# A change to a kernel

A Trainium2 kernel in raw Bass. Each change is traced through the code before it is run; then its result is given, and at the end why.

## The inputs

From the reference program:

~~~python
kernel_name = 'mk_conv_preact_d2_conv_nchw256_r4_df77d2'
~~~

The reference program's inputs, by name, type and shape:

~~~text
x: float32 [8, 64, 16, 16]
L0_conv_in_proj_w: float32 [324, 64]
L0_conv_conv_w: float32 [128, 4]
L0_conv_conv_b: float32 [128]
L0_conv_dt_bias: float32 [4]
L0_conv_A_log: float32 [4]
L0_conv_D: float32 [4]
L0_conv_norm_w: float32 [64]
L0_conv_out_proj_w: float32 [64, 128]
L0_conv_se_w1: float32 [16, 64]
L0_conv_se_b1: float32 [16]
L0_conv_se_w2: float32 [64, 16]
L0_conv_se_b2: float32 [64]
L1_conv_bn1_g: float32 [64]
L1_conv_bn1_b: float32 [64]
L1_conv_bn1_m: float32 [64]
L1_conv_bn1_v: float32 [64]
L1_conv_conv1_w: float32 [64, 64, 3, 3]
L1_conv_bn2_g: float32 [64]
L1_conv_bn2_b: float32 [64]
L1_conv_bn2_m: float32 [64]
L1_conv_bn2_v: float32 [64]
L1_conv_conv2_w: float32 [64, 64, 3, 3]
L1_conv_threshold: float32 [1]
~~~

## The kernel

This version passes the check below. Parts that the changes do not touch are left out, as marked.

~~~python
from contextlib import ExitStack
import numpy as np
import concourse.bass as bass
from concourse import mybir
ALU = mybir.AluOpType
ACT = mybir.ActivationFunctionType
AX = mybir.AxisListType
F32 = mybir.dt.float32
BF16 = mybir.dt.bfloat16
P = 128
BATCH, CH, SIDE = 8, 64, 16
TOK = SIDE * SIDE
HALF_B = BATCH // 2
COLS = HALF_B * TOK
BANK = 512
HEADS, HDIM, NST, TAPS = 4, 16, 32, 4
CHUNK = 64
TILES = BATCH * TOK // P
IH = TILES * HEADS
PSIDE = SIDE + 2
W33 = 9 * CH
PARTS = 3
GRP = 16
GROUPS = IH // GRP
SELK = 2 * PARTS * GRP
EPS = 1e-5
MAGIC = 1.5 * 2.0 ** 23
LEVELS = 255.0
_z = (1 + np.cos(np.pi * (np.arange(64) + 0.5) / 64)) / 18
_s = np.sqrt(_z)
SERIES = [float(c) for c in np.polyfit(_z, np.arctanh(_s) / _s, 6)]
V_CWX, V_CBX = 0, 4
V_CWB, V_CBB = 5, 9
V_CWC, V_CBC = 10, 14
V_D, V_NW = 15, 16
# ... lines 36 to 38 left out
V_TH = 27
V_DTB, V_ALOG = 28, 32
V_PAIR = 36
V_N = 36 + P
K_ID, K_HALF, K_ROW, K_ES, K_EM, K_DELTA, K_SEL = 0, 128, 256, 320, 448, 480, 544
K_N = 576
A_XS, A_B, A_C, A_DT, A_Z = 0, 128, 384, 640, 648
A_N = 776
B_Z0, B_X0, B_O1, B_O2, B_F1, B_F2 = 0, 128, 256, 384, 512, 544
B_N = 672
def build(nc, x, wa, wb, vec, cst, c1n, c1t, c2t, out):
    with ExitStack() as ctx:
        def sb(name, shape, dt=F32):
            return ctx.enter_context(nc.sbuf_tensor(name, shape, dt))
        def sem(name):
            return ctx.enter_context(nc.semaphore(name))
        x_sb = sb("x_sb", [P, HALF_B, TOK])
        wa_sb = sb("wa_sb", [P, A_N])
        wb_sb = sb("wb_sb", [P, B_N])
        vc = sb("vc", [P, V_N])
# ... lines 59 to 62 left out
        ident = cs[:, K_ID:K_ID + P]
# ... lines 64 to 118 left out
        ms = sb("ms", [P, TILES])
        sd = sb("sd", [P, TILES])
# ... lines 121 to 123 left out
        on = sb("on", [P, TILES, CH])
        wo2 = sb("wo2", [P, P])
# ... lines 126 to 139 left out
        h1 = sb("h1", [P, HALF_B, PSIDE, PSIDE], BF16)
        h2 = sb("h2", [P, HALF_B, PSIDE, PSIDE], BF16)
        o_sb = sb("o_sb", [P, HALF_B, TOK])
        preload = sb("preload", [P, 1])
        wk1 = sb("wk1", [P, 9, 2, CH], BF16)
        wk2 = sb("wk2", [P, 9, 2, CH], BF16)
# ... lines 146 to 151 left out
        ps = ctx.enter_context(nc.psum_tensor("ps", [P, 8, BANK], F32))
        XS, BB, CB, DTB, ZB, STAT, WARM = (0, 1), 2, 3, 4, (5, 6), 7, 6
        SPREAD, XTB = (2, 3), (0, 1)
        GB, BTB = (5, 6), 7
        Z0B, X0B = (5, 7), (6, 4)
        SB, YA, YI, OUT_T, SSQ, PO = (2, 3), (0, 1), (5, 6), (5, 6), (2, 3), (4, 7)
        SE, C1, C2 = (0, 1), (2, 3), (5, 6, 2)
        ld_x0, ld_x1, ld_wa, ld_vec, ld_cst, ld_wb = (sem(n) for n in ("ld_x0", "ld_x1", "ld_wa", "ld_vec", "ld_cst", "ld_wb"))
# ... lines 160 to 162 left out
        zero_bf, zero_dam, zero_m_dve, zero_mm, zero_xdz, zero_h, zero_c, zero_conv = (
            sem(n) for n in ("zero_bf", "zero_dam", "zero_m_dve", "zero_mm", "zero_xdz", "zero_h", "zero_c", "zero_conv"))
# ... lines 165 to 167 left out
        xs_proj, b_proj, c_proj, dt_proj, z_proj, z0_proj, x0_proj = (
            sem(n) for n in ("xs_proj", "b_proj", "c_proj", "dt_proj", "z_proj", "z0_proj", "x0_proj"))
# ... lines 170 to 173 left out
        row_ready, rows_sb, prow_ready, emr_ready, pt_ready, pt_sb = (
            sem(n) for n in ("row_ready", "rows_sb", "prow_ready", "emr_ready", "pt_ready", "pt_sb"))
        spread, scanned = sem("spread"), sem("scanned")
        silu_z, gate_sb, gated0 = sem("silu_z"), sem("gate_sb"), sem("gated0")
        g_ready, g_sb, m_dve, m_pool = sem("g_ready"), sem("g_sb"), sem("m_dve"), sem("m_pool")
        xt_ready, bt_ready, bt_sb, xd_ready, x2_ready = (
            sem(n) for n in ("xt_ready", "bt_ready", "bt_sb", "xd_ready", "x2_ready"))
        s_ready, h_ready, hb_dve, hb_act, yi_ready, yp_ready, ya_ready = (
            sem(n) for n in ("s_ready", "h_ready", "hb_dve", "hb_act", "yi_ready", "yp_ready", "ya_ready"))
        yg_ready, ysq_ready, out_t, ssq_ready, ms_ready, sd_ready, on_ready, o_ready = (
            sem(n) for n in ("yg_ready", "ysq_ready", "out_t", "ssq_ready", "ms_ready", "sd_ready", "on_ready", "o_ready"))
        g0_sum, osum_ready = sem("g0_sum"), sem("osum_ready")
        s4_ready, f1_ready, f1_sb, f2_ready, sg_ready, x1_ready = (
            sem(n) for n in ("s4_ready", "f1_ready", "f1_sb", "f2_ready", "sg_ready", "x1_ready"))
        relu1, h1_ready, conv1, relu2, h2_ready, conv2, o_done = (
            sem(n) for n in ("relu1", "h1_ready", "conv1", "relu2", "h2_ready", "conv2", "o_done"))
        a4_ready, aw_ready, w_mm, w_dve, w_act = (sem(n) for n in ("a4_ready", "aw_ready", "w_mm", "w_dve", "w_act"))
        std_ready, w_norm, w_int, wq_ready, bn_ready, norm_w_ready = (
            sem(n) for n in ("std_ready", "w_norm", "w_int", "wq_ready", "bn_ready", "norm_w_ready"))
        block = ctx.enter_context(nc.Block())
        tiles = [(j, b, k) for j in range(2) for b in range(2) for k in range(2)]
        def tile(j, b, k, h=0):
            return 8 * j + 4 * b + 2 * k + h
        def wide(ap, n):
            return ap.unsqueeze(2).broadcast_to([ap.shape[0], ap.shape[1], n])
        @block.sync
        def _(sp):
            sp.dma_start(x_sb[:, 0:2, :], x[:, 0:2, :]).then_inc(ld_x0, 16)
            sp.dma_start(vc[:, :], vec).then_inc(ld_vec, 16)
            sp.dma_start(wa_sb[:, :], wa).then_inc(ld_wa, 16)
            sp.dma_start(w2t[:, :], c2t).then_inc(ld_w2t, 16)
            sp.dma_start(w1t[:, :], c1t).then_inc(ld_w1t, 16)
            for m, bs in enumerate((slice(0, 2), slice(2, 3), slice(3, 4))):
                sp.wait_ge(o_done, m + 1)
                sp.dma_start(out[:, bs, :], o_sb[:, bs, :]).then_inc(st_out, 16)
            sp.wait_ge(st_out, 48)
        @block.tensor
        def _(pe):
            mul = nc.tensor.matmul
            def pair_stats(bank, col, turn):
                o = ps[:, bank, col:col + 2 * HALF_B].rearrange("p (b e) -> p b e", e=2)
                pe.wait_ge(mv_ready, turn)
                mul(o, pair, mv[:, :, :], start=True, stop=False)
                pe.wait_ge(msq_ready, turn)
                mul(o[:, :, 1], pair, msq[:, :], start=False, stop=True).then_inc(gm_ready, 1)
            def keep_warm(count, bank=WARM):
                for _ in range(count):
                    mul(ps[:, bank, :], zbf[:, 0:P], zbf[:, :], start=True, stop=True)
            pe.wait_ge(zero_bf, 1)
            keep_warm(10)
            pe.wait_ge(ld_vec, 16)
            pair_stats(STAT, 0, 1)
            keep_warm(8)
            pe.wait_ge(ld_wa, 16)
            for j in range(2):
# ... lines 229 to 240 left out
            pe.wait_ge(ld_cst, 16)
            nc.tensor.transpose(ps[0:1, STAT, 8:8 + CH], aw[0:CH, 1:2], ident[0:CH, 0:CH])
            mul(ps[:, STAT, 0:1], pair, aw[:, 0:1], start=True, stop=True).then_inc(w_mm, 1)
            for m in range(2):
# ... lines 245 to 256 left out
            mul(ps[:, STAT, 96:99], half_ones, sc[:, 8:11], start=True, stop=True).then_inc(w_mm, 1)
            keep_warm(4)
            for m in range(2):
                mul(ps[:, ZB[m], :], wa_sb[:, A_Z:A_Z + P], u[:, 2 * m:2 * m + 2, :], start=True, stop=True).then_inc(z_proj, 1)
# ... lines 261 to 269 left out
            def spread_rows(g):
                if g >= 2:
                    pe.wait_ge(scanned, g - 1)
                for e in range(8):
                    grp, at = divmod(8 * g + e, GRP)
                    last = mul(ps[:, SPREAD[g % 2], CHUNK * e:CHUNK * e + CHUNK], sel[:, at, :], rows3[:, grp, :],
                               start=True, stop=True)
                last.then_inc(spread, 1)
            def inner_products(b, c):
                k, c2 = divmod(c, 2)
                return mul(ps[64 * c2:64 * c2 + 64, GB[b], 256 * k:256 * k + 256], bc[:, b, CHUNK * c:CHUNK * c + CHUNK],
                           cblk[:, b, c, :, :], start=True, stop=True)
            def x_to_tokens(j):
                pe.wait_ge(x_silu, 2 - j)
                for b in range(2):
                    for k in range(2):
                        col = P * (2 * b + k)
                        last = nc.tensor.transpose(ps[:, XTB[j], col:col + P], xc[:, 2 * j + b, P * k:P * k + P], ident)
                last.then_inc(xt_ready, 1)
            pe.wait_ge(rows_sb, 1)
# ... lines 290 to 296 left out
                    start=True, stop=True)
            pe.wait_ge(emr_ready, 1)
            mul(ps[:, DTB, 448:480], cs[:, K_ES:K_ES + P], emr[:, :], start=True, stop=True).then_inc(pt_ready, 1)
            spread_rows(2)
            pe.wait_ge(w_dve, 3)
            mul(ps[:, STAT, 112:114], half_ones, sc[:, 16:18], start=True, stop=True).then_inc(w_mm, 1)
            spread_rows(3)
            for part in range(4):
                spread_rows(part + 4)
                if part == 0:
                    pe.wait_ge(silu_z, 2)
                    pe.wait_ge(c_silu, 4)
                    pe.wait_ge(b_silu, 1)
                b, c = divmod(2 * part, 4)
                inner_products(b, c)
                inner_products(b, c + 1).then_inc(g_ready, 1)
                if part == 1:
                    x_to_tokens(1)
            x_to_tokens(0)
            pe.wait_ge(w_dve, 4)
            for b in range(2):
                for k in range(2):
                    last = nc.tensor.transpose(ps[:, BTB, P * (2 * b + k):P * (2 * b + k) + P], bc[:, b, P * k:P * k + P], ident)
            last.then_inc(bt_ready, 1)
            pe.wait_ge(ld_wb, 16)
            pe.wait_ge(g_sb, 4)
            for m in range(2):
                if m == 1:
                    pe.wait_ge(bt_sb, 1)
                    pe.wait_ge(pt_sb, 2)
                mul(ps[:, Z0B[m], :], wb_sb[:, B_Z0:B_Z0 + P], u[:, 2 * m:2 * m + 2, :], start=True, stop=True).then_inc(z0_proj, 1)
                mul(ps[:, X0B[m], :], wb_sb[:, B_X0:B_X0 + P], u[:, 2 * m:2 * m + 2, :], start=True, stop=True).then_inc(x0_proj, 1)
            pe.wait_ge(scanned, 8)
            pe.wait_ge(bt_sb, 1)
            pe.wait_ge(x2_ready, 2)
            for c in range(3):
                k, c2 = divmod(c, 2)
                for b in range(2):
                    for q in range(4):
                        i = tile(q % 2, b, k, q // 2)
                        col = (k * 2 + b) * CH
                        last = mul(ps[32 * q:32 * q + 32, SB[c2], col:col + CH], bt[64 * c2:64 * c2 + 64, 2 * b + k, q, :],
                                   x2[64 * c2:64 * c2 + 64, i, :, :], start=True, stop=True, tile_position=(64 * c2, 32 * q))
            last.then_inc(s_ready, 1)
            def inside(j, b):
                for k in range(2):
                    for e in range(2):
                        for h in range(2):
                            for pr in range(2):
                                q0 = 64 * h + 32 * pr
                                i, head = tile(j, b, k, h), 2 * pr + e
                                col = P * (2 * b + k)
                                mul(ps[q0:q0 + 32, YA[j], col:col + P], xdz[:, i, head, :, :], mm[:, i, head, :, :],
                                    start=(b, k, e) == (0, 0, 0), stop=False)
            pe.wait_ge(xd_ready, 4)
            pe.wait_ge(m_dve, 1)
            pe.wait_ge(m_pool, 1)
            inside(0, 0)
            pe.wait_ge(m_dve, 2)
            pe.wait_ge(m_pool, 2)
            inside(0, 1)
            pe.wait_ge(gate_sb, 2)
            pe.wait_ge(hb_dve, 2)
            pe.wait_ge(hb_act, 2)
            pe.wait_ge(c_silu, 5)
            for j in range(2):
                for b in range(2):
                    for c in range(4):
                        k, c2 = divmod(c, 2)
                        col = P * (2 * b + k)
                        o = ps[64 * c2:64 * c2 + 64, YI[j], col:col + P]
                        if c == 0:
                            last = mul(o, zbf[:, 0:CHUNK], zbf[:, 0:P], start=True, stop=True)
                        else:
                            last = mul(o, csilu[:, b, CHUNK * c:CHUNK * c + CHUNK], hblk[:, c - 1, b, j, :, :], start=True, stop=True)
                last.then_inc(yi_ready, 1)
            def from_states(j):
                pe.wait_ge(yp_ready, j + 1)
                for b in range(2):
                    for k in range(2):
                        col = P * (2 * b + k)
                        i = tile(j, b, k)
                        last = mul(ps[:, YA[j], col:col + P], yp[:, i:i + 2, :].rearrange("p h e -> p (h e)"), ident,
                                   start=False, stop=(b, k) == (1, 1))
                last.then_inc(ya_ready, 1)
            pe.wait_ge(m_dve, 3)
            pe.wait_ge(m_pool, 3)
            inside(1, 0)
            from_states(0)
            pe.wait_ge(m_dve, 4)
            pe.wait_ge(m_pool, 4)
            inside(1, 1)
            pe.wait_ge(h_ready, 1)
            from_states(1)
            pe.wait_ge(gated0, 2)
            for m in range(2):
                mul(ps[:, PO[m], :], wb_sb[:, B_O1:B_O1 + P], g0[:, BANK * m:BANK * m + BANK], start=True, stop=False)
            pe.wait_ge(norm_w_ready, 1)
            pe.wait_ge(h_ready, 1)
            for j in range(2):
                pe.wait_ge(yp_ready, 2)
                pe.wait_ge(ysq_ready, j + 1)
                for t in range(4):
                    at = slice(BANK * j + P * t, BANK * j + P * t + P)
                    last = mul(ps[:, SSQ[j], P * t:P * t + P], ysq[:, at], half_ones, start=True, stop=True)
                last.then_inc(ssq_ready, 1)
                for t in range(4):
                    at = slice(BANK * j + P * t, BANK * j + P * t + P)
                    last = mul(ps[:, OUT_T[j], P * t:P * t + P], yg[:, at], wo2[:, :], start=True, stop=True)
                last.then_inc(out_t, 1)
            for j in range(2):
                pe.wait_ge(on_ready, j + 1)
                pe.wait_ge(yg_ready, 2)
                pe.wait_ge(g0_sum, 1)
                mul(ps[:, SE[j], 16:18], wb_sb[:, B_O1:B_O1 + P], g0s[:, 2 * j:2 * j + 2], start=True, stop=False)
                for b in range(2):
                    for k in range(2):
                        i = tile(j, b, k)
                        last = mul(ps[:, SE[j], 16 + b:17 + b], on[:, i:i + 2, :].rearrange("p h e -> p (h e)"), ones[:, :],
                                   start=False, stop=(b, k) == (1, 1))
                last.then_inc(osum_ready, 1)
                for t in range(4):
                    i = 8 * j + 2 * t
                    last = mul(ps[:, PO[j], P * t:P * t + P], on[:, i:i + 2, :].rearrange("p h e -> p (h e)"), ident,
                               start=False, stop=(t == 3))
                last.then_inc(o_ready, 1)
            keep_warm(4)
            pe.wait_ge(s4_ready, 1)
            mul(ps[0:32, SE[0], 0:4], wb_sb[:, B_F1:B_F1 + 32], s4[:, :], start=True, stop=True).then_inc(f1_ready, 1)
            keep_warm(1)
            pe.wait_ge(f1_sb, 1)
            mul(ps[:, SE[1], 0:4], wb_sb[0:32, B_F2:B_F2 + P], f1[:, :], start=True, stop=True).then_inc(f2_ready, 1)
            keep_warm(15)
            pair_stats(SE[0], 8, 2)
            keep_warm(15)
            def conv(o, wk, src, bs):
                for tap in range(9):
                    dy, dx = divmod(tap, 3)
                    last = mul(o, wk[:, tap, :, :], src[:, bs, dy:dy + SIDE, dx:dx + SIDE], start=(tap == 0), stop=(tap == 8))
                return last
            pe.wait_ge(wq_ready, 2)
            for m in range(2):
                pe.wait_ge(h1_ready, m + 1)
                conv(ps[:, C1[m], :], wk1, h1, slice(2 * m, 2 * m + 2)).then_inc(conv1, 1)
            pe.wait_ge(wq_ready, 4)
            pe.wait_ge(h2_ready, 1)
            conv(ps[:, C2[0], :], wk2, h2, slice(0, 2)).then_inc(conv2, 1)
            pe.wait_ge(h2_ready, 2)
            for b in (2, 3):
                conv(ps[:, C2[b - 1], 0:TOK], wk2, h2, slice(b, b + 1)).then_inc(conv2, 1)
        @block.scalar
        def _(act):
            go = nc.scalar.activation
            act.dma_start(x_sb[:, 2:4, :], x[:, 2:4, :]).then_inc(ld_x1, 16)
            act.dma_start(w1n[:, :], c1n).then_inc(ld_w1n, 16)
            act.dma_start(cs[:, :], cst).then_inc(ld_cst, 16)
            act.dma_start(wb_sb[:, :], wb).then_inc(ld_wb, 16)
            act.wait_ge(ld_vec, 16)
            go(aexp[:, :], vc[:, V_ALOG:V_ALOG + HEADS], ACT.Exp).then_inc(a_ready, 1)
            act.wait_ge(nbias_ready, 1)
            for b in (1, 3):
# ... lines 458 to 460 left out
            for m in range(2):
                act.wait_ge(xs_proj, m + 1)
                go(xc[:, 2 * m:2 * m + 2, :], ps[:, XS[m], :].rearrange("p (b t) -> p b t", b=2), ACT.Identity,
                   scale=vc[:, V_CWX + TAPS - 1:V_CWX + TAPS], bias=vc[:, V_CBX:V_CBX + 1]).then_inc(x_tap, 1)
            act.wait_ge(b_proj, 1)
            b_src = ps[:, BB, :].rearrange("p (b t) -> p b t", b=2)
            go(bc[:, :, :], b_src, ACT.Identity, scale=vc[:, V_CWB + TAPS - 1:V_CWB + TAPS], bias=vc[:, V_CBB:V_CBB + 1]).then_inc(b_tap, 1)
            go(btap[:, 0, :, :], b_src, ACT.Copy, scale=vc[:, V_CWB:V_CWB + 1]).then_inc(b_tap, 1)
            act.wait_ge(c_proj, 1)
            go(cc[:, :, :], ps[:, CB, :].rearrange("p (b t) -> p b t", b=2), ACT.Identity,
               scale=vc[:, V_CWC + TAPS - 1:V_CWC + TAPS], bias=vc[:, V_CBC:V_CBC + 1]).then_inc(c_tap, 1)
            act.wait_ge(w_dve, 2)
            go(sc[:, 25:26], sc[:, 24:25], ACT.Exp).then_inc(w_act, 1)
# ... lines 474 to 478 left out
            for k in range(1, TAPS - 1):
                go(btap[:, k, :, :], b_src, ACT.Copy, scale=vc[:, V_CWB + k:V_CWB + k + 1]).then_inc(b_tap, 1)
            for k in range(TAPS - 1):
                go(xtap[:, k, :, :], ps[:, XS[1], :].rearrange("p (b t) -> p b t", b=2), ACT.Copy,
                   scale=vc[:, V_CWX + k:V_CWX + k + 1]).then_inc(x_tap1, 1)
            for m in range(2):
                act.wait_ge(z_proj, m + 1)
# ... lines 486 to 494 left out
            act.wait_ge(pt_ready, 1)
            go(pt[:, :], ps[:, DTB, 384:384 + IH], ACT.Copy).then_inc(pt_sb, 1)
            go(eb[:, :], ps[:, DTB, 448:480], ACT.Copy).then_inc(pt_sb, 1)
            def x_silu_of(m, done):
                act.wait_ge(done, 1)
                go(xc[:, 2 * m:2 * m + 2, :], xc[:, 2 * m:2 * m + 2, :], ACT.Silu).then_inc(x_silu, 1)
            def g_out(b):
                act.wait_ge(g_ready, 2 * b + 2)
                o = gsb[:, :, :].rearrange("p (j b k h) t -> p b k h j t", j=2, b=2, k=2)[:, b]
                src = ps[:, GB[b], :].rearrange("p (k h j t) -> p k h j t", k=2, h=2, j=2)
                for k in range(2):
                    go(o[:, k], src[:, k], ACT.Copy).then_inc(g_sb, 1)
            x_silu_of(1, x_conv1)
            g_out(0)
            x_silu_of(0, x_conv)
            g_out(1)
            act.wait_ge(bt_ready, 1)
            go(bt[:, :, :, :].rearrange("p c q n -> p (c q n)"), ps[:, BTB, :], ACT.Copy).then_inc(bt_sb, 1)
            for m in range(2):
                act.wait_ge(z0_proj, m + 1)
                go(sg0[:, BANK * m:BANK * m + BANK], ps[:, Z0B[m], :], ACT.Silu)
                act.wait_ge(x0_proj, m + 1)
                go(x0_sb[:, BANK * m:BANK * m + BANK], ps[:, X0B[m], :], ACT.Copy).then_inc(gate_sb, 1)
            act.wait_ge(h_ready, 1)
            act.wait_ge(zero_h, 1)
            for q in (2, 3):
                s = slice(32 * q, 32 * q + 32)
                go(hblk[s, :, :, q % 2, q // 2, :], hc[s, :, :, :], ACT.Copy).then_inc(hb_act, 1)
            go(preload[:, :], vc[:, V_V1:V_V1 + 1], ACT.Sqrt)
            def signed_weights(c, w, wk):
                act.wait_ge(w_int, c + 1)
                act.wait_ge(zero_conv, 1)
                for h in range(2):
                    s = slice(64 * h, 64 * h + 64)
                    go(wk[s, :, h, :], w[s, :].rearrange("p (a c) -> p a c", c=CH), ACT.Copy, scale=2.0, bias=-LEVELS).then_inc(wq_ready, 1)
            for j in range(2):
                act.wait_ge(yg_ready, j + 1)
                go(ysq[:, BANK * j:BANK * j + BANK], yg[:, BANK * j:BANK * j + BANK], ACT.Square).then_inc(ysq_ready, 1)
            act.wait_ge(std_ready, 1)
            for c, (w, ld) in enumerate(((w1t, ld_w1t), (w2t, ld_w2t))):
                act.wait_ge(ld, 16)
                go(w[:, :], w[:, :], ACT.Identity, scale=sc[:, 40 + c:41 + c], bias=sc[:, 44 + c:45 + c]).then_inc(w_norm, 1)
            for j in range(2):
                act.wait_ge(ms_ready, j + 1)
                go(sd[:, 8 * j:8 * j + 8], ms[:, 8 * j:8 * j + 8], ACT.Sqrt).then_inc(sd_ready, 1)
            go(preload[:, :], vc[:, V_V1:V_V1 + 1], ACT.Sigmoid)
            act.wait_ge(f1_ready, 1)
            go(f1[:, :], ps[0:32, SE[0], 0:4], ACT.Relu, scale=1.0 / TOK, bias=vc[0:32, V_SB1:V_SB1 + 1]).then_inc(f1_sb, 1)
            act.wait_ge(f2_ready, 1)
            go(sg[:, :], ps[:, SE[1], 0:4], ACT.Sigmoid, bias=vc[:, V_SB2:V_SB2 + 1]).then_inc(sg_ready, 1)
            signed_weights(0, w1t, wk1)
            act.wait_ge(a4_ready, 2)
            for b in (0, 2):
                go(qa[:, b, :], x1[:, b, :], ACT.Relu, scale=a4[:, b:b + 1], bias=b4[:, b:b + 1]).then_inc(relu1, 1)
            signed_weights(1, w2t, wk2)
            act.wait_ge(bn_ready, 1)
            for m in range(2):
                act.wait_ge(conv1, m + 1)
                go(qc[:, 2 * m:2 * m + 2, :], ps[:, C1[m], :].rearrange("p (b t) -> p b t", b=2), ACT.Relu,
                   scale=bnp[:, 2:3], bias=bnp[:, 3:4]).then_inc(relu2, 1)
        @block.vector
        def _(dve):
            n = [0]
            def seal(ins):
                n[0] += 1
                ins.then_inc(dve_step, 1)
                dve.wait_ge(dve_step, n[0])
            vec_ = nc.vector
            ts, tt, stt = vec_.tensor_scalar, vec_.tensor_tensor, vec_.scalar_tensor_tensor
            def channel_stats(turn):
                for b in range(HALF_B):
                    last = vec_.bn_aggr(mv[:, b, :], st[:, b, :])
                last.then_inc(mv_ready, 1)
                dve.wait_ge(mv_ready, turn)
                tt(msq[:, :], mv[:, :, 0], mv[:, :, 0], ALU.mult).then_inc(msq_ready, 1)
            def group_stats(bank, col, turn):
                g = ps[:, bank, col:col + 2 * HALF_B].rearrange("p (b e) -> p b e", e=2)
                dve.wait_ge(gm_ready, turn)
                seal(vec_.tensor_copy(gmean[:, :], g[:, :, 0]))
                seal(stt(gvar[:, :], gmean[:, :], -1.0, gmean[:, :], ALU.mult, ALU.mult))
                stt(gvar[:, :], g[:, :, 1], EPS, gvar[:, :], ALU.add, ALU.add).then_inc(var_ready, 1)
            def negative_bias(turn):
                dve.wait_ge(rstd_ready, turn)
                stt(nbias[:, :], gmean[:, :], -1.0, rstd[:, :], ALU.mult, ALU.mult).then_inc(nbias_ready, 1)
                dve.wait_ge(nbias_ready, turn)
# ... lines 580 to 603 left out
            dve.wait_ge(dt_proj, 1)
            dt_b = vc[:, V_DTB:V_DTB + HEADS].unsqueeze(1).broadcast_to([P, TILES, HEADS])
            tt(dtx[:, :].rearrange("p (i h) -> p i h", h=HEADS), ps[:, DTB, 0:IH].rearrange("p (i h) -> p i h", h=HEADS),
               dt_b, ALU.add).then_inc(dt_arg, 1)
            dve.wait_ge(dt_arg, 1)
            stt(dta[:, :], dtx[:, :], -1.0, dtx[:, :], ALU.mult, ALU.min).then_inc(dt_neg, 1)
            ts(dtx[:, :], dtx[:, :], 0.0, None, ALU.max)
            dve.wait_ge(w_mm, 1)
            seal(ts(sc[:, 0:1], ps[:, STAT, 0:1], 1.0 / W33, None, ALU.mult))
            vec_.reduce_max(mxr[:, :], ps[0:1, STAT, 8:8 + CH], AX.X).then_inc(w_dve, 1)
            dve.wait_ge(dt_exp, 1)
            seal(ts(dtz[:, :], dtb[:, :], 2.0, None, ALU.add))
            seal(vec_.reciprocal(dtz[:, :], dtz[:, :]))
            seal(tt(dta[:, :], dtb[:, :], dtz[:, :], ALU.mult))
            seal(tt(dtz[:, :], dta[:, :], dta[:, :], ALU.mult))
            seal(ts(dtp[:, :], dtz[:, :], SERIES[0], None, ALU.mult))
            dve.wait_ge(w_mm, 2)
            vec_.reciprocal(sc[:, 1:2], ps[:, STAT, 80:81])
            seal(stt(dtp[:, :], dtp[:, :], SERIES[1], dtz[:, :], ALU.add, ALU.mult))
            tt(sc[:, 2:3], sc[:, 0:1], sc[:, 1:2], ALU.mult)
            seal(stt(dtp[:, :], dtp[:, :], SERIES[2], dtz[:, :], ALU.add, ALU.mult))
            tt(sc[:, 8:9], sc[:, 2:3], vc[:, V_TH:V_TH + 1], ALU.is_gt)
            ts(sc[:, 24:25], sc[:, 2:3], vc[:, V_TH:V_TH + 1], -1.0, ALU.subtract, ALU.mult)
            seal(stt(dtp[:, :], dtp[:, :], SERIES[3], dtz[:, :], ALU.add, ALU.mult))
            tt(sc[:, 9:10], wmv[:, 0, 0:1], sc[:, 8:9], ALU.mult)
# ... lines 629 to 636 left out
            def c_earlier_tap(k):
                d = TAPS - 1 - k
                return stt(cc[:, :, d:], ps[:, CB, :].rearrange("p (b t) -> p b t", b=2)[:, :, 0:TOK - d],
                           vc[:, V_CWC + k:V_CWC + k + 1], cc[:, :, d:], ALU.mult, ALU.add)
            def x_earlier_tap(k):
                d = TAPS - 1 - k
                ins = stt(xc[:, 0:2, d:], ps[:, XS[0], :].rearrange("p (b t) -> p b t", b=2)[:, :, 0:TOK - d],
                          vc[:, V_CWX + k:V_CWX + k + 1], xc[:, 0:2, d:], ALU.mult, ALU.add)
                if k == TAPS - 2:
                    ins.then_inc(x_conv, 1)
                else:
                    seal(ins)
            def parts(step):
                for c2 in range(2):
# ... lines 651 to 659 left out
                    else:
                        ins = tt(damp[s, :, c2, 2, :], r3, damp[s, :, c2, 1, :], ALU.subtract).then_inc(parts_ready, 1)
                return ins
            dve.wait_ge(zero_dam, 1)
            dve.wait_ge(c_tap, 1)
# ... lines 665 to 671 left out
            seal(parts(2))
            ts(sc[:, 4:6], sc[:, 13:15], sc[:, 15:16], None, ALU.mult)
            parts(3)
            seal(c_earlier_tap(1))
# ... lines 676 to 680 left out
            seal(tt(sc[:, 6:8], sc[:, 6:8], sc[:, 6:8], ALU.mult))
            ts(emr[:, :], cs[:, K_EM:K_EM + 32], prow[:, CHUNK - 1:CHUNK], None, ALU.mult).then_inc(emr_ready, 1)
            c_earlier_tap(2).then_inc(c_conv, 1)
            seal(tt(sc[:, 6:8], sc[:, 6:8], wmv[:, :, 1], ALU.add))
            ts(sc[:, 16:18], sc[:, 6:8], sc[:, 8:9], float(W33), ALU.mult, ALU.mult).then_inc(w_dve, 1)
            def products(g):
                dve.wait_ge(spread, g + 1)
                dst = ell[:, 2 * g:2 * g + 2, :, :].rearrange("p i h t -> p (i h t)")
                vec_.tensor_tensor_scan(dst, ps[:, SPREAD[g % 2], :], delta[:, :], 0.0, ALU.mult, ALU.add).then_inc(scanned, 1)
# ... lines 690 to 700 left out
            def dt_x(j):
                dve.wait_ge(xt_ready, 2 - j)
                src = ps[:, XTB[j], :].rearrange("p (i r e d) -> p i r e d", r=2, e=2, d=HDIM)
                for e in range(2):
                    i8 = slice(8 * j, 8 * j + 8)
                    tt(xdz_v[:, i8, :, e, e, :], src[:, :, :, e, :],
                       dt_v[:, i8, :, e].unsqueeze(3).broadcast_to([P, 8, 2, HDIM]), ALU.mult).then_inc(xd_ready, 1)
# ... lines 708 to 718 left out
            def blocks(j, b):
                i4 = slice(8 * j + 4 * b, 8 * j + 4 * b + 4)
                g = gsb[0:64, i4, :].unsqueeze(2).broadcast_to([64, 4, HEADS, CHUNK])
                tt(mm[0:64, i4, :, 0, :], ell[0:64, i4, :, :], g, ALU.mult).then_inc(m_dve, 1)
# ... lines 723 to 727 left out
            dve.wait_ge(s_ready, 1)
            dve.wait_ge(pt_sb, 2)
            sa = ps[:, SB[0], 0:256].rearrange("p (k b e) -> p k b e", k=2, b=2)
            sbk = ps[:, SB[1], 0:128].rearrange("p (b e) -> p b e", b=2)
            ebv = eb[:, :].rearrange("p (b c h) -> p b c h", b=2, c=4)
            def decay(dst, src, c):
                for b in range(2):
                    last = tt(dst[:, b, :].rearrange("p (h e) -> p h e", e=HDIM), src[:, b, :].rearrange("p (h e) -> p h e", e=HDIM),
                              wide(ebv[:, b, c, :], HDIM), ALU.mult)
                seal(last)
# ... lines 738 to 747 left out
            def decayed(j):
                dve.wait_ge(yi_ready, j + 1)
                tt(yp[:, 8 * j:8 * j + 8, :].rearrange("p i (h e) -> p (i h) e", e=HDIM),
                   ps[:, YI[j], :].rearrange("p (i e) -> p i e", e=HDIM), wide(pt[:, 32 * j:32 * j + 32], HDIM),
                   ALU.mult).then_inc(yp_ready, 1)
            def gated_y(j):
                at = slice(BANK * j, BANK * j + BANK)
                dve.wait_ge(ya_ready, j + 1)
                seal(stt(y1[:, at], xc[:, 2 * j:2 * j + 2, :].rearrange("p b t -> p (b t)"), vc[:, V_D:V_D + 1], ps[:, YA[j], :],
                         ALU.mult, ALU.add))
                tt(yg[:, at], y1[:, at], sz[:, at], ALU.mult).then_inc(yg_ready, 1)
            def integer_weights(c, w):
                dve.wait_ge(w_norm, c + 1)
                seal(ts(w[:, :], w[:, :], 1.0, -1.0, ALU.min, ALU.max))
                seal(ts(w[:, :], w[:, :], 1.0, LEVELS / 2, ALU.add, ALU.mult))
                ts(w[:, :], w[:, :], MAGIC, MAGIC, ALU.add, ALU.subtract).then_inc(w_int, 1)
# ... lines 764 to 769 left out
            dve.wait_ge(gated0, 2)
            vec_.tensor_reduce(g0s[:, :], g0[:, :].rearrange("p (b t) -> p b t", b=HALF_B), AX.X, ALU.add).then_inc(g0_sum, 1)
            for j in range(2):
                at = slice(8 * j, 8 * j + 8)
                dve.wait_ge(ssq_ready, j + 1)
                ts(ms[:, at], ps[:, SSQ[j], :].rearrange("p (i e) -> p i e", e=CH)[:, :, 0], 1.0 / CH, EPS,
                   ALU.mult, ALU.add).then_inc(ms_ready, 1)
                dve.wait_ge(sd_ready, j + 1)
                seal(vec_.reciprocal(r0[:, at], sd[:, at]))
                seal(tt(rt[:, at], ms[:, at], r0[:, at], ALU.mult))
                seal(tt(rt[:, at], rt[:, at], r0[:, at], ALU.mult))
                seal(ts(rt[:, at], rt[:, at], -0.5, 1.5, ALU.mult, ALU.add))
                seal(tt(rr[:, at], rt[:, at], r0[:, at], ALU.mult))
                dve.wait_ge(out_t, j + 1)
                tt(on[:, at, :], ps[:, OUT_T[j], :].rearrange("p (i e) -> p i e", e=CH), wide(rr[:, at], CH), ALU.mult).then_inc(on_ready, 1)
            dve.wait_ge(osum_ready, 2)
            for j in range(2):
# ... lines 787 to 789 left out
            dve.wait_ge(sg_ready, 1)
            dve.wait_ge(o_ready, 2)
            def residual(b):
                stt(x1[:, b, :], ps[:, PO[b // 2], TOK * (b % 2):TOK * (b % 2) + TOK], sg[:, b:b + 1], x_sb[:, b, :],
                    ALU.mult, ALU.add).then_inc(x1_ready, 1)
            residual(0)
# ... lines 796 to 805 left out
            dve.wait_ge(bn_ready, 1)
            ts(a4[:, :], rstd[:, :], bnp[:, 0:1], None, ALU.mult).then_inc(a4_ready, 1)
            ts(b4[:, :], nbias[:, :], bnp[:, 0:1], bnp[:, 1:2], ALU.mult, ALU.add).then_inc(a4_ready, 1)
            dve.wait_ge(a4_ready, 2)
            dve.wait_ge(zero_conv, 1)
            for m in range(2):
                b = 2 * m + 1
# ... lines 813 to 815 left out
                seal(ts(qb[:, bs, :], qa[:, bs, :], 0.0, LEVELS, ALU.max, ALU.min))
                ts(h1[:, bs, 1:1 + SIDE, 1:1 + SIDE], qb[:, bs, :].rearrange("p b (y x) -> p b y x", x=SIDE), MAGIC, MAGIC,
                   ALU.add, ALU.subtract).then_inc(h1_ready, 1)
            seal(ts(onep[:, :], rstd[:, :], 1.0, None, ALU.add))
            for b in range(HALF_B):
                last = ts(res[:, b, :], x1[:, b, :], onep[:, b:b + 1], nbias[:, b:b + 1], ALU.mult, ALU.add)
            seal(last)
            for m in range(2):
# ... lines 824 to 827 left out
                seal(ts(qb[:, bs, :], qc[:, bs, :], LEVELS, MAGIC, ALU.min, ALU.add))
                ts(h2[:, bs, 1:1 + SIDE, 1:1 + SIDE], qb[:, bs, :].rearrange("p b (y x) -> p b y x", x=SIDE), MAGIC, None,
                   ALU.subtract).then_inc(h2_ready, 1)
            for m, (bank, bs) in enumerate(((C2[0], slice(0, 2)), (C2[1], slice(2, 3)), (C2[2], slice(3, 4)))):
# ... lines 832 to 836 left out
        def _(pool):
            n = [0]
            def seal(ins):
                n[0] += 1
                ins.then_inc(pool_step, 1)
                pool.wait_ge(pool_step, n[0])
# ... lines 843 to 864 left out
            gp.memset(xdz[:, :, :, :, :], 0.0).then_inc(zero_xdz, 1)
            pool.wait_ge(zero_xdz, 1)
            gp.memset(cblk[:, :, :, :, :], 0.0).then_inc(zero_c, 1)
            pool.wait_ge(zero_c, 1)
            for k in range(TAPS - 1):
                d = TAPS - 1 - k
                pool.wait_ge(b_tap, k + 2)
                ins = gp.tensor_tensor(bc[:, :, d:], bc[:, :, d:], btap[:, k, :, 0:TOK - d], ALU.add)
                if k < TAPS - 2:
                    seal(ins)
                else:
                    ins.then_inc(b_conv, 1)
            pool.wait_ge(b_conv, 1)
            for k in range(TAPS - 1):
                d = TAPS - 1 - k
                pool.wait_ge(x_tap1, k + 1)
                ins = gp.tensor_tensor(xc[:, 2:4, d:], xc[:, 2:4, d:], xtap[:, k, :, 0:TOK - d], ALU.add)
                if k < TAPS - 2:
                    seal(ins)
                else:
                    ins.then_inc(x_conv1, 1)
            pool.wait_ge(x_conv1, 1)
            gp.memset(hblk[:, :, :, :, :, :], 0.0).then_inc(zero_h, 1)
            pool.wait_ge(zero_h, 1)
            for t in (wk1, wk2, h1):
                seal(gp.memset(t[:, :, :, :], 0.0))
            gp.memset(h2[:, :, :, :], 0.0).then_inc(zero_conv, 1)
            pool.wait_ge(zero_conv, 1)
            pool.wait_ge(ld_vec, 16)
            pool.wait_ge(ld_wb, 16)
            gp.tensor_scalar(wo2[:, :], wb_sb[:, B_O2:B_O2 + P], vc[:, V_NW:V_NW + 1], None, ALU.mult).then_inc(norm_w_ready, 1)
            pool.wait_ge(norm_w_ready, 1)
            def blocks(j, b):
                i4 = slice(8 * j + 4 * b, 8 * j + 4 * b + 4)
                g = gsb[64:P, i4, :].unsqueeze(2).broadcast_to([64, 4, HEADS, CHUNK])
                gp.tensor_tensor(mm[64:P, i4, :, 1, :], ell[64:P, i4, :, :], g, ALU.mult).then_inc(m_pool, 1)
            pool.wait_ge(g_sb, 4)
            for unit in range(4):
                pool.wait_ge(scanned, 2 * unit + 2)
                if unit > 0:
                    pool.wait_ge(m_pool, unit)
                blocks(unit // 2, unit % 2)
            pool.wait_ge(m_pool, 4)
            pool.wait_ge(gate_sb, 2)
            for m in range(2):
                at = slice(BANK * m, BANK * m + BANK)
                gp.tensor_tensor(g0[:, at], sg0[:, at], x0_sb[:, at], ALU.mult).then_inc(gated0, 1)
                pool.wait_ge(gated0, m + 1)
            pool.wait_ge(w_dve, 4)
            seal(gp.memset(sc[:, 32:34], 0.5))
            seal(gp.memset(sc[:, 34:36], -1.0))
            seal(gp.tensor_scalar(sc[:, 36:37], sc[:, 12:13], float(W33), -1.0, ALU.mult, ALU.add))
            seal(gp.tensor_tensor(sc[:, 36:37], sc[:, 36:37], sc[:, 34:35], ALU.pow))
            seal(gp.tensor_scalar(sc[:, 38:40], sc[:, 18:20], sc[:, 36:37], None, ALU.mult))
            seal(gp.tensor_tensor(sc[:, 38:40], sc[:, 38:40], sc[:, 32:34], ALU.pow))
            seal(gp.tensor_scalar(sc[:, 38:40], sc[:, 38:40], 1e-6, None, ALU.add))
            seal(gp.tensor_tensor(sc[:, 40:42], sc[:, 38:40], sc[:, 34:36], ALU.pow))
            seal(gp.tensor_tensor(sc[:, 42:44], sc[:, 4:6], sc[:, 34:36], ALU.mult))
            gp.tensor_tensor(sc[:, 44:46], sc[:, 42:44], sc[:, 40:42], ALU.mult).then_inc(std_ready, 1)
            pool.wait_ge(std_ready, 1)
            seal(gp.tensor_scalar(bnp[:, 4:5], vc[:, V_V1:V_V1 + 1], EPS, None, ALU.add))
            seal(gp.tensor_scalar(bnp[:, 5:6], vc[:, V_V2:V_V2 + 1], EPS, None, ALU.add))
            seal(gp.tensor_tensor(bnp[:, 4:6], bnp[:, 4:6], mhalf[:, 0:2], ALU.pow))
            seal(gp.tensor_tensor(bnp[:, 4:5], bnp[:, 4:5], vc[:, V_G1:V_G1 + 1], ALU.mult))
            seal(gp.tensor_tensor(bnp[:, 5:6], bnp[:, 5:6], vc[:, V_G2:V_G2 + 1], ALU.mult))
            seal(gp.tensor_tensor(bnp[:, 6:7], bnp[:, 4:5], vc[:, V_M1:V_M1 + 1], ALU.mult))
            seal(gp.tensor_tensor(bnp[:, 7:8], bnp[:, 5:6], vc[:, V_M2:V_M2 + 1], ALU.mult))
            seal(gp.tensor_tensor(bnp[:, 6:7], vc[:, V_B1:V_B1 + 1], bnp[:, 6:7], ALU.subtract))
            seal(gp.tensor_tensor(bnp[:, 7:8], vc[:, V_B2:V_B2 + 1], bnp[:, 7:8], ALU.subtract))
            seal(gp.tensor_scalar(bnp[:, 0:1], bnp[:, 4:5], LEVELS, None, ALU.mult))
            seal(gp.tensor_scalar(bnp[:, 1:2], bnp[:, 6:7], LEVELS, None, ALU.mult))
            pool.wait_ge(w_act, 1)
            pool.wait_ge(w_dve, 2)
            seal(gp.tensor_scalar(sc[:, 26:27], sc[:, 25:26], 1.0, None, ALU.add))
            seal(gp.memset(sc[:, 28:29], -1.0))
            seal(gp.tensor_tensor(sc[:, 26:27], sc[:, 26:27], sc[:, 28:29], ALU.pow))
            seal(gp.tensor_tensor(sc[:, 27:28], sc[:, 8:9], sc[:, 26:27], ALU.subtract))
            seal(gp.tensor_tensor(sc[:, 27:28], sc[:, 27:28], sc[:, 26:27], ALU.add))
            seal(gp.tensor_tensor(bnp[:, 2:3], bnp[:, 5:6], sc[:, 27:28], ALU.mult))
            seal(gp.tensor_scalar(bnp[:, 2:3], bnp[:, 2:3], 1.0 / LEVELS, None, ALU.mult))
            seal(gp.tensor_tensor(bnp[:, 3:4], bnp[:, 7:8], sc[:, 27:28], ALU.mult))
            gp.tensor_scalar(bnp[:, 3:4], bnp[:, 3:4], LEVELS, None, ALU.mult).then_inc(bn_ready, 1)
            pool.wait_ge(bn_ready, 1)
            pool.wait_ge(var_ready, 2)
            gp.tensor_tensor(rstd[:, :], gvar[:, :], mhalf[:, :], ALU.pow).then_inc(rstd_ready, 1)
def constants():
    c = np.zeros((P, K_N), np.float32)
    r = np.arange(P)
    c[:, K_ID:K_ID + P] = np.eye(P)
    c[:, K_HALF:K_HALF + P] = r[:, None] // 64 == r[None] // 64
    t = np.arange(CHUNK)
    c[:, K_ROW:K_ROW + CHUNK] = (r[:, None] % 64 == t) & (t > 0)
    rc2, rj, rb, rk, rhalf, rh = r // 64, r // 32 % 2, r // 16 % 2, r // 8 % 2, r // 4 % 2, r % 4
    rq = 2 * rhalf + rj
    c[:, K_ES:K_ES + P] = rq[:, None] == r[None] // 32
    m = np.arange(32)
    c[:, K_EM:K_EM + 32] = (rb[:, None] == m // 16) & ((2 * rk + rc2)[:, None] == m // 4 % 4) & (rh[:, None] == m % 4)
    c[:, K_DELTA:K_DELTA + CHUNK] = r[:, None] % 64 == t
    k = np.arange(SELK)
    c[0:SELK, K_SEL:K_SEL + 2 * GRP] = (k[:, None] % GRP == m // 2) & (k[:, None] // (PARTS * GRP) == m % 2)
    return c
def twice(w):
    k, n = w.shape
    o = np.zeros((2, k, 2, n), w.dtype)
    o[0, :, 0] = w
    o[1, :, 1] = w
    return o.reshape(2 * k, 2 * n)
def kernel(x, L0_conv_in_proj_w, L0_conv_conv_w, L0_conv_conv_b, L0_conv_dt_bias, L0_conv_A_log, L0_conv_D, L0_conv_norm_w,
           L0_conv_out_proj_w, L0_conv_se_w1, L0_conv_se_b1, L0_conv_se_w2, L0_conv_se_b2, L1_conv_bn1_g, L1_conv_bn1_b,
# ... lines 974 to 989 left out
    wb = np.zeros((P, B_N), f)
    wb[:, B_Z0:B_Z0 + P] = twice(wt[:, 0:64])
    wb[:, B_X0:B_X0 + P] = twice(wt[:, 64:128])
    wb[:, B_O1:B_O1 + P] = twice(ot[0:64])
    wb[:, B_O2:B_O2 + P] = twice(ot[64:128])
    wb[:, B_F1:B_F1 + 32] = twice(np.asarray(L0_conv_se_w1).T)
    wb[0:32, B_F2:B_F2 + P] = twice(np.asarray(L0_conv_se_w2).T)
    vec = np.zeros((P, V_N), f)
    cw, cb = np.asarray(L0_conv_conv_w), np.asarray(L0_conv_conv_b)
    for col, s, rep in ((V_CWX, slice(0, 64), 2), (V_CWB, slice(64, 96), 4), (V_CWC, slice(96, 128), 4)):
        vec[:, col:col + TAPS] = np.tile(cw[s], (rep, 1))
        vec[:, col + TAPS] = np.tile(cb[s], rep)
    vec[:, V_D] = np.tile(np.repeat(np.asarray(L0_conv_D), HDIM), 2)
    for col, a in ((V_NW, L0_conv_norm_w), (V_G1, L1_conv_bn1_g), (V_B1, L1_conv_bn1_b), (V_M1, L1_conv_bn1_m),
                   (V_V1, L1_conv_bn1_v), (V_G2, L1_conv_bn2_g), (V_B2, L1_conv_bn2_b), (V_M2, L1_conv_bn2_m),
                   (V_V2, L1_conv_bn2_v), (V_SB2, L0_conv_se_b2)):
        vec[:, col] = np.tile(np.asarray(a), 2)
    vec[0:32, V_SB1] = np.tile(np.asarray(L0_conv_se_b1), 2)
# ... lines 1008 to 1010 left out
    r = np.arange(P)
    vec[:, V_PAIR:V_PAIR + P] = 0.5 * (r[:, None] // 2 == r[None] // 2)
    w1, w2 = np.asarray(L1_conv_conv1_w), np.asarray(L1_conv_conv2_w)
    arrays = {
        "x_in": np.asarray(x).reshape(2, HALF_B, CH, TOK).transpose(0, 2, 1, 3).reshape(P, HALF_B, TOK),
        "wa_in": wa, "wb_in": wb, "vec_in": vec, "cst_in": constants(),
        "c1n_in": np.tile(w1.reshape(CH, W33), (2, 1)),
        "c1t_in": np.tile(w1.transpose(1, 2, 3, 0).reshape(CH, W33), (2, 1)),
        "c2t_in": np.tile(w2.transpose(1, 2, 3, 0).reshape(CH, W33), (2, 1)),
    }
    arrays = {k: np.ascontiguousarray(a) for k, a in arrays.items()}
    nc = bacc.Bacc("TRN2", target_bir_lowering=False, num_devices=1)
    args = [nc.dram_tensor(k, a.shape, F32, kind="ExternalInput").ap() for k, a in arrays.items()]
    out = nc.dram_tensor("out", (P, HALF_B, TOK), F32, kind="ExternalOutput").ap()
    build(nc, *args, out)
    ran = run_bass_kernel_spmd(nc, [arrays], core_ids=[0])
    return ran.results[0]["out"].reshape(2, CH, HALF_B, TOK).transpose(0, 2, 1, 3).reshape(BATCH, CH, SIDE, SIDE)
~~~

## The check

Each version is built for the chip and then run in the instruction-level simulator with its race detector on. The run must end, and the outputs must be finite and agree with the reference within bounds. A version can fail by a data race, a semaphore race, a deadlock, NaN or inf, wrong values, a read of memory that it has not written, or a refusal by the build. The simulator fills memory that was never written with NaN and refuses most reads of bytes that still belong to an earlier tile. The race detector takes semaphore waits and drains, with what follows from them, as order. Queue order serves between TensorE's matmuls and transposes, except in the row-tile case below; on another engine it does not order a compute instruction's write after an earlier compute instruction's read, whatever the distance. It also counts as data races, when nothing orders them, two engines on one PSUM bank and 32-partition quadrant, reads included; two matmuls from different row tiles of one tiling mode into one bank and quadrant; and two Pool instructions in which different Q7 cores both read or both write the same 16 partitions, the cores being counted from each operand's start partition. A wait on an engine's compute instruction covers its earlier compute instructions. Most reads of SBUF or PSUM bytes last written under another tensor's name are refused, padding included.

## Change 1, to the kernel above

~~~diff
--- before.py
+++ after.py
@@ -318,14 +318,12 @@
                 for k in range(2):
                     last = nc.tensor.transpose(ps[:, BTB, P * (2 * b + k):P * (2 * b + k) + P], bc[:, b, P * k:P * k + P], ident)
             last.then_inc(bt_ready, 1)
+            def gate(m):
+                mul(ps[:, Z0B[m], :], wb_sb[:, B_Z0:B_Z0 + P], u[:, 2 * m:2 * m + 2, :], start=True, stop=True).then_inc(z0_proj, 1)
+                mul(ps[:, X0B[m], :], wb_sb[:, B_X0:B_X0 + P], u[:, 2 * m:2 * m + 2, :], start=True, stop=True).then_inc(x0_proj, 1)
             pe.wait_ge(ld_wb, 16)
             pe.wait_ge(g_sb, 4)
-            for m in range(2):
-                if m == 1:
-                    pe.wait_ge(bt_sb, 1)
-                    pe.wait_ge(pt_sb, 2)
-                mul(ps[:, Z0B[m], :], wb_sb[:, B_Z0:B_Z0 + P], u[:, 2 * m:2 * m + 2, :], start=True, stop=True).then_inc(z0_proj, 1)
-                mul(ps[:, X0B[m], :], wb_sb[:, B_X0:B_X0 + P], u[:, 2 * m:2 * m + 2, :], start=True, stop=True).then_inc(x0_proj, 1)
+            gate(0)
             pe.wait_ge(scanned, 8)
             pe.wait_ge(bt_sb, 1)
             pe.wait_ge(x2_ready, 2)
@@ -338,6 +336,8 @@
                         last = mul(ps[32 * q:32 * q + 32, SB[c2], col:col + CH], bt[64 * c2:64 * c2 + 64, 2 * b + k, q, :],
                                    x2[64 * c2:64 * c2 + 64, i, :, :], start=True, stop=True, tile_position=(64 * c2, 32 * q))
             last.then_inc(s_ready, 1)
+            pe.wait_ge(pt_sb, 2)
+            gate(1)
             def inside(j, b):
                 for k in range(2):
                     for e in range(2):
@@ -355,7 +355,7 @@
             pe.wait_ge(m_dve, 2)
             pe.wait_ge(m_pool, 2)
             inside(0, 1)
-            pe.wait_ge(gate_sb, 2)
+            pe.wait_ge(gate_sb, 1)
             pe.wait_ge(hb_dve, 2)
             pe.wait_ge(hb_act, 2)
             pe.wait_ge(c_silu, 5)
@@ -404,10 +404,8 @@
                     at = slice(BANK * j + P * t, BANK * j + P * t + P)
                     last = mul(ps[:, OUT_T[j], P * t:P * t + P], yg[:, at], wo2[:, :], start=True, stop=True)
                 last.then_inc(out_t, 1)
-            for j in range(2):
-                pe.wait_ge(on_ready, j + 1)
-                pe.wait_ge(yg_ready, 2)
-                pe.wait_ge(g0_sum, 1)
+            keep_warm(2, SSQ[0])
+            def out_sums(j):
                 mul(ps[:, SE[j], 16:18], wb_sb[:, B_O1:B_O1 + P], g0s[:, 2 * j:2 * j + 2], start=True, stop=False)
                 for b in range(2):
                     for k in range(2):
@@ -415,15 +413,26 @@
                         last = mul(ps[:, SE[j], 16 + b:17 + b], on[:, i:i + 2, :].rearrange("p h e -> p (h e)"), ones[:, :],
                                    start=False, stop=(b, k) == (1, 1))
                 last.then_inc(osum_ready, 1)
-                for t in range(4):
-                    i = 8 * j + 2 * t
-                    last = mul(ps[:, PO[j], P * t:P * t + P], on[:, i:i + 2, :].rearrange("p h e -> p (h e)"), ident,
-                               start=False, stop=(t == 3))
-                last.then_inc(o_ready, 1)
-            keep_warm(4)
+            def back(j, t):
+                i = 8 * j + 2 * t
+                return mul(ps[:, PO[j], P * t:P * t + P], on[:, i:i + 2, :].rearrange("p h e -> p (h e)"), ident,
+                           start=False, stop=(t == 3))
+            pe.wait_ge(yg_ready, 2)
+            pe.wait_ge(g0_sum, 1)
+            pe.wait_ge(on_ready, 1)
+            out_sums(0)
+            for t in range(4):
+                last = back(0, t)
+            last.then_inc(o_ready, 1)
+            keep_warm(2, SSQ[0])
+            pe.wait_ge(on_ready, 2)
+            out_sums(1)
+            back(1, 0)
+            back(1, 1)
             pe.wait_ge(s4_ready, 1)
             mul(ps[0:32, SE[0], 0:4], wb_sb[:, B_F1:B_F1 + 32], s4[:, :], start=True, stop=True).then_inc(f1_ready, 1)
-            keep_warm(1)
+            back(1, 2)
+            back(1, 3).then_inc(o_ready, 1)
             pe.wait_ge(f1_sb, 1)
             mul(ps[:, SE[1], 0:4], wb_sb[0:32, B_F2:B_F2 + P], f1[:, :], start=True, stop=True).then_inc(f2_ready, 1)
             keep_warm(15)
@@ -523,20 +532,19 @@
             go(preload[:, :], vc[:, V_V1:V_V1 + 1], ACT.Sqrt)
             def signed_weights(c, w, wk):
                 act.wait_ge(w_int, c + 1)
-                act.wait_ge(zero_conv, 1)
                 for h in range(2):
                     s = slice(64 * h, 64 * h + 64)
                     go(wk[s, :, h, :], w[s, :].rearrange("p (a c) -> p a c", c=CH), ACT.Copy, scale=2.0, bias=-LEVELS).then_inc(wq_ready, 1)
             for j in range(2):
                 act.wait_ge(yg_ready, j + 1)
                 go(ysq[:, BANK * j:BANK * j + BANK], yg[:, BANK * j:BANK * j + BANK], ACT.Square).then_inc(ysq_ready, 1)
+            for j in range(2):
+                act.wait_ge(ms_ready, j + 1)
+                go(sd[:, 8 * j:8 * j + 8], ms[:, 8 * j:8 * j + 8], ACT.Sqrt).then_inc(sd_ready, 1)
             act.wait_ge(std_ready, 1)
             for c, (w, ld) in enumerate(((w1t, ld_w1t), (w2t, ld_w2t))):
                 act.wait_ge(ld, 16)
                 go(w[:, :], w[:, :], ACT.Identity, scale=sc[:, 40 + c:41 + c], bias=sc[:, 44 + c:45 + c]).then_inc(w_norm, 1)
-            for j in range(2):
-                act.wait_ge(ms_ready, j + 1)
-                go(sd[:, 8 * j:8 * j + 8], ms[:, 8 * j:8 * j + 8], ACT.Sqrt).then_inc(sd_ready, 1)
             go(preload[:, :], vc[:, V_V1:V_V1 + 1], ACT.Sigmoid)
             act.wait_ge(f1_ready, 1)
             go(f1[:, :], ps[0:32, SE[0], 0:4], ACT.Relu, scale=1.0 / TOK, bias=vc[0:32, V_SB1:V_SB1 + 1]).then_inc(f1_sb, 1)
@@ -886,14 +894,8 @@
             pool.wait_ge(x_conv1, 1)
             gp.memset(hblk[:, :, :, :, :, :], 0.0).then_inc(zero_h, 1)
             pool.wait_ge(zero_h, 1)
-            for t in (wk1, wk2, h1):
+            for t in (wk1, wk2):
                 seal(gp.memset(t[:, :, :, :], 0.0))
-            gp.memset(h2[:, :, :, :], 0.0).then_inc(zero_conv, 1)
-            pool.wait_ge(zero_conv, 1)
-            pool.wait_ge(ld_vec, 16)
-            pool.wait_ge(ld_wb, 16)
-            gp.tensor_scalar(wo2[:, :], wb_sb[:, B_O2:B_O2 + P], vc[:, V_NW:V_NW + 1], None, ALU.mult).then_inc(norm_w_ready, 1)
-            pool.wait_ge(norm_w_ready, 1)
             def blocks(j, b):
                 i4 = slice(8 * j + 4 * b, 8 * j + 4 * b + 4)
                 g = gsb[64:P, i4, :].unsqueeze(2).broadcast_to([64, 4, HEADS, CHUNK])
@@ -910,6 +912,13 @@
                 at = slice(BANK * m, BANK * m + BANK)
                 gp.tensor_tensor(g0[:, at], sg0[:, at], x0_sb[:, at], ALU.mult).then_inc(gated0, 1)
                 pool.wait_ge(gated0, m + 1)
+            pool.wait_ge(ld_vec, 16)
+            pool.wait_ge(ld_wb, 16)
+            gp.tensor_scalar(wo2[:, :], wb_sb[:, B_O2:B_O2 + P], vc[:, V_NW:V_NW + 1], None, ALU.mult).then_inc(norm_w_ready, 1)
+            pool.wait_ge(norm_w_ready, 1)
+            seal(gp.memset(h1[:, :, :, :], 0.0))
+            gp.memset(h2[:, :, :, :], 0.0).then_inc(zero_conv, 1)
+            pool.wait_ge(zero_conv, 1)
             pool.wait_ge(w_dve, 4)
             seal(gp.memset(sc[:, 32:34], 0.5))
             seal(gp.memset(sc[:, 34:36], -1.0))
~~~

### Trace

1. The hunks in order.
- H1 (PE): the gate matmuls become `gate(m)`; only `gate(0)` (banks Z0B[0]=5, X0B[0]=6) stays in place.
- H2 (PE): `pe.wait_ge(pt_sb, 2)` and `gate(1)` (banks 7, 4) move behind `s_ready`.
- H3 (PE): `gate_sb` 2 becomes 1 before the YI writes (banks 5, 6).
- H4 (PE): `keep_warm(2, SSQ[0])` (bank 2) is added after the `ssq_ready`/`out_t` loop; `out_sums(j)` is split out (SE banks 0, 1).
- H5 (PE): `back(j, t)` (PO banks 4, 7); a second `keep_warm(2, SSQ[0])`; `back(1, ·)` is placed around the f1 matmul; `keep_warm(4)` and `keep_warm(1)` go.
- H6 (ACT): the `zero_conv` wait is dropped from `signed_weights`; the Sqrt loop (`sd`, `ms_ready`, `sd_ready`) moves ahead of `w_norm`.
- H7 (Pool): the `h1`/`h2` memsets, `zero_conv`, `wo2` and `norm_w_ready` leave the early place; `wk1`, `wk2` stay sealed.
- H8 (Pool): the same lines return after `gated0`.

2. H1. `gate(0)` overwrites GB = (5, 6), which ACT reads in `g_out`. `pe.wait_ge(g_sb, 4)` stays in front, and `g_out` gives two increments per b, four in all. The removed block carried `bt_sb` 1 and `pt_sb` 2, both for m = 1 only; step 3 follows them.

3. H2. `gate(1)` writes bank 7 (BTB, read by ACT into `bt`) and bank 4 (DTB, read into `pt` and `eb`). `pe.wait_ge(bt_sb, 1)` precedes the S matmuls and so precedes `gate(1)`. `pt_sb` 2 is directly in front. Does a row-tile conflict arise with the S matmuls? Those write SB = (2, 3), while `gate(1)` writes 7 and 4, so no bank is shared. Does a cycle form? `gate(1)` now needs `x2_ready` 2, and ACT's `hb_act` comes after its m = 1 gate copy. PE issues `gate(1)` before it waits on `hb_act`, so that edge points forward. The producer of `x2_ready` is left out and is not judged.

4. H3. YI = (5, 6) were read by ACT at m = 0: Silu from bank 5, then the copy from bank 6 with `.then_inc(gate_sb, 1)`. A wait on a compute instruction covers the engine's earlier compute instructions, so `gate_sb` 1 covers both. Banks 7 and 4 are next written by `mul(ps[:, PO[m], :], ... start=True`. That follows `pe.wait_ge(gated0, 2)`, and Pool raises `gated0` after `pool.wait_ge(gate_sb, 2)`. In addition `hb_act` 2 comes from ACT instructions after the m = 1 copy, which orders the same reads.

5. H4, the first `keep_warm(2, SSQ[0])`. It issues `mul(ps[:, 2, :], zbf[:, 0:P], zbf[:, :], start=True, stop=True)` twice, covering all 128 partitions and 512 columns of bank 2. The loop before it by hand:
- j = 0: wait `ysq_ready` 1, four matmuls into bank 2, `ssq_ready` = 1, four matmuls into bank 5, `out_t` = 1.
- j = 1: wait `ysq_ready` 2, bank 3, `ssq_ready` = 2, bank 6, `out_t` = 2.
- Then `keep_warm` writes bank 2 with no wait in front.

The reader of bank 2 is DVE: `dve.wait_ge(ssq_ready, j + 1)`, then `ts(ms[:, at], ps[:, SSQ[j], :]...).then_inc(ms_ready, 1)` at j = 0. Is that read ordered before the warm-up write?

6. What PE has waited on at that point. No PE line waits on `ms_ready`. The indirect routes:
- `ysq_ready` 2 comes from ACT's Square loop, which waits on `yg_ready` 2. In ACT's new order the `ms_ready` waits come after both Squares, so `ysq_ready` carries nothing about `ms`.
- `yg_ready` 2 and `yp_ready` 2 come from `gated_y` and `decayed`. Their calls are not in the printed lines; lines 764 to 769 are left out. The printed lines still settle it. If `gated_y(1)` came after the `ms` loop, DVE would wait for `sd_ready` 1 before raising `yg_ready` 2. ACT raises `sd_ready` only after the Square that waits for `yg_ready` 2, in both versions, so the passing code would hang. Both increments therefore precede the `ms` read.
- `norm_w_ready` 1 comes from Pool after `gated0` 2. Pool has waited on `scanned`, `g_sb` and `gate_sb`, all earlier than `ssq_ready`.
- `g0_sum` 1 and `on_ready` 1 are waited on after this `keep_warm`. Of these, `on_ready` 1 is the first that follows the `ms` read.

Nothing orders DVE's read of bank 2 against the two PE writes. The Trainium skill, page "PSUM — Partial Sum Buffer", states that a TensorE write and a VectorE read on one bank and quadrant collide, whether or not the bytes overlap. Here they overlap too: DVE reads columns 0, 64, …, 448. The removed `keep_warm(4)` used bank 6 after `on_ready` 2, which covered DVE's OUT_T[1] read; the new call has no such cover. This is a data race. On a schedule where DVE is late, `ms` would also be formed from the warm-up product, not from the sums of squares.

7. H5, the second `keep_warm(2, SSQ[0])`. It follows `pe.wait_ge(on_ready, 1)`, a DVE instruction later than the j = 0 `ms` read, so bank 2 is free there. DVE's j = 1 read is on bank 3.

8. H5, `out_sums`. Banks 0 and 1 are YA, read by `gated_y`; `pe.wait_ge(yg_ready, 2)` stays in front. `g0s` is covered by `g0_sum` 1. `on[:, 0:8]` needs `on_ready` 1 and `on[:, 8:16]` needs `on_ready` 2; both waits precede their readers. `osum_ready` still reaches 2.

9. H5, `back(1, t)` with i = 8, 10, 12, 14 into bank 7, `start=False`. The f1 matmul between them has `start=True` on bank 0. The same PSUM page states that such a matmul clears the bits of its own bank only, so bank 7 keeps accumulating. `o_ready` reaches 2 at `back(1, 3)`, after `s4_ready`. DVE waits on `o_ready` 2 only after `sg_ready`, which itself follows f1 and f2, so no cycle forms. The line raising `s4_ready` is left out.

10. H6 and H7, `wk1` and `wk2`. ACT writes them in `signed_weights` without `zero_conv`. Pool's sealed memsets precede `std_ready` in Pool's stream, and `act.wait_ge(std_ready, 1)` precedes `signed_weights`, which orders them. PE's `conv` reads them after `wq_ready`, which inherits that order.

11. H6, the Sqrt move. ACT now waits on `ms_ready` 2 before `w_norm`. DVE's `ms` loop needs `sd_ready` 1 and 2, which now arrive earlier. A hang would need `integer_weights`, which waits on `w_norm`, to be called before the `ms` loop. Its call sites are left out, so this is not judged.

12. H8. `wo2` is read by PE after `pe.wait_ge(norm_w_ready, 1)`, which follows the `gated0` 2 wait; Pool raises it right after `gated0`. `h1` and `h2` are written by DVE after `dve.wait_ge(zero_conv, 1)`. The `h1` memset is sealed before the `h2` memset raises `zero_conv`, so both borders are zero before the convolutions read them.

13. Weighing. The unordered pair in steps 5 and 6, DVE's `ms` read of bank 2 against the first `keep_warm(2, SSQ[0])`, is present on every schedule, because no semaphore path joins them. It ranks first. Wrong `ms` values would follow from it only on some timings. A hang through `integer_weights` rests on left-out lines and is not counted. The forecast is that the race detector reports a PSUM data race on bank 2.

Verdict before the run: it fails with a data race (chance of passing: 3 in 100).

### Result

The version failed with a data race.

~~~text
PsumBankConflict: PSUM bank conflict (core 0): PE WRITE(ps) and the earlier DVE READ(ps) both use PSUM bank 2, partitions 0-31, and nothing orders them: the earlier instruction is DVE instruction #111 and engine PE is only synchronized with DVE instructions through #109.
Prior Instruction I-823 : DVE TensorScalarPtr wait:S[ssq_ready]>=1 out=[dt.float32@ms_set:[[16, 128], [1, 8]]] in=[dt.float32@ps_set+1024:[[4096, 128], [64, 8]], 0.015625, 0.00001] op0=AluOpType.mult reverse0=False op1=AluOpType.add reverse1=False apply_transpose=False is_tensor_scalar_addr=False is_scalar_tensor_tensor=False is_tensor_tensor_scan=False negate_second_output=False  update:S[ms_ready]++1
Current Instruction I-407 :  PE Matmult out=[dt.float32@ps_set+1024:[[4096, 128], [1, 512]]] in=[dt.bfloat16@zbf_set:[[512, 128], [1, 512]], dt.bfloat16@zbf_set:[[512, 128], [1, 128]]] start_tensor_calc=True stop_tensor_calc=True tile_size=(128, 128) tile_position=(0, 0) 
~~~

## Trying a fix

Steps 5 and 6 found it: DVE #111, the j = 0 `ms` read, and PE's first `keep_warm(2, SSQ[0])` share bank 2, while PE is synchronized only through DVE #109. The repair tried here makes the warm-up wait for that read; `ms_ready` 1 marks exactly its completion.

~~~diff
--- before.py
+++ after.py
@@ -405,4 +405,5 @@
                     last = mul(ps[:, OUT_T[j], P * t:P * t + P], yg[:, at], wo2[:, :], start=True, stop=True)
                 last.then_inc(out_t, 1)
+            pe.wait_ge(ms_ready, 1)
             keep_warm(2, SSQ[0])
             def out_sums(j):
~~~

DVE raises `ms_ready` 1 from the read itself and needs only `ssq_ready` 1, which PE has already issued, so no cycle forms. The second increment follows `sd_ready` 1, after the counted one. Step 11's hang is unlikely: the message shows the `ms` read executed, so `integer_weights` did not block DVE before it. A fault in left-out lines that the first stop hid remains the main risk. Chance of passing: 92 in 100.

The patched version passed the check.

The pass confirms that `ms_ready` 1 orders the `ms` read before the warm-up writes and that no hang occurs; the patched version was not run on a chip. The patch cures the fault and gives up only the overlap of these matmuls with that read. Placing the call behind `pe.wait_ge(on_ready, 1)` would also order the pair, but through a later DVE instruction than is needed. "needs only `ssq_ready` 1": DVE also waits for `gated0` 2 before the read, as PE did earlier.

## Why change 1 failed

The rule comes from the check and from the Trainium skill, "PSUM — Partial Sum Buffer": the accesses of two engines to one bank and 32-partition quadrant must be ordered, here by a semaphore wait. Before the change, PE's next write to bank 2 after the sums of squares was the first convolution, behind `h1_ready` 1. A chip is exposed too (not run): by that page an overlap raises `PSUM_COLLISION` and colliding reads mostly return wrong data.

The trace in hindsight. Steps 5 and 6 decided it, and they hold. Step 6 placed `gated_y` and `decayed` by inference over left-out lines, and the message agrees with that placing. Steps 3, 9 and 11 left the producer of `x2_ready`, the line raising `s4_ready` and the `integer_weights` calls unjudged. The patched version keeps all those lines and adds one wait, so its run settles the possible hang of step 11 in the simulator: none occurs. The trace named no second fault, and none showed.

To carry over. When a warm-up or dummy matmul is added or pointed at another PSUM bank, find the VectorE and ScalarE accesses of that bank, reads and writes, on both sides of it. Check that each is ordered before or after the matmul where their quadrants overlap. A wait on the access itself or on a later compute instruction of its engine gives that order, and so does a chain of waits through another engine.
